# A change to a kernel

A Trainium2 kernel in Tile for eight cores. Each change is traced through the code before it is run; then its result is given, and at the end why.

## The kernel

This version passes the check below.

~~~python
from concourse import mybir
BF = mybir.dt.bfloat16
F16 = mybir.dt.float16
F32 = mybir.dt.float32
I32 = mybir.dt.int32
ALU = mybir.AluOpType
ACT = mybir.ActivationFunctionType
AX = mybir.AxisListType
def _tap(name, ap):
    pass
def input_shard_spec():
    return {"x": (("core_a", "core_b", "hbm"), None, None, None)}
def _compute(tc, ins, mine, sb, ps, done):
    nc = tc.nc
    V, S, G, T = nc.vector, nc.scalar, nc.gpsimd, nc.tensor
    def sbt(shape, dt, name):
        return sb.tile(shape, dt, name=name)
    x = ins["x"]
    cw4 = ins["L0_tok_conv_w"]
    cwh = cw4[:].rearrange("(h i) j s d -> h (i j) (s d)", h=2)
    X = sbt([128, 8 * 192], BF, "X")
    wt = sbt([128, 5, 2, 384], BF, "wt")
    wh = sbt([128, 2, 128], BF, "wh")
    Xr = sbt([128, 192], BF, "Xr")
    Xh = sbt([128, 4, 2, 64], BF, "Xh")
    warm = sbt([128, 512], BF, "warm")
    ident = sbt([128, 128], F32, "ident")
    tiny = sbt([128, 4], F32, "tiny")
    V.memset(ident[:], 1.0)
    V.memset(warm[:], 0.0)
    V.memset(tiny[:], -0.5)
    nhalf = tiny[:, 0:1]
    V.memset(wt[0:32, 4, 0, :], 0.0)
    V.memset(wt[96:128, 3, 1, :], 0.0)
    V.memset(wt[0:1, 2, :, :], 0.0)
    V.memset(wt[96:128, 1, :, :], 0.0)
    V.memset(wh[:], 0.0)
    V.memset(Xr[:], 0.0)
    V.memset(Xh[:], 0.0)
    V.memset(Xh[0:64, :, 0, 48:49], 1.0)
    xh = x[:].rearrange("b (p h i) w c -> h (b p) (i w c)", p=4, h=2)
    xrow = x[:].rearrange("b i w c -> (b i) (w c)")
    def cslice(rows, cols):
        return cwh[:, rows, cols].rearrange("h p f -> p h f")
    nc.sync.dma_start(out=X[0:64, :], in_=xh[0])
    nc.scalar.dma_start(out=X[64:128, :], in_=xh[1])
    nc.sync.dma_start(out=wt[:, 0, :, :], in_=cslice(slice(0, 128), slice(0, 384)))
    nc.scalar.dma_start(out=wt[0:112, 3, :, :], in_=cslice(slice(16, 128), slice(1152, 1536)))
    nc.sync.dma_start(out=wt[16:128, 4, :, :], in_=cslice(slice(0, 112), slice(1536, 1920)))
    nc.scalar.dma_start(out=wt[0:112, 1, :, :], in_=cslice(slice(1, 113), slice(384, 768)))
    nc.sync.dma_start(out=wt[16:128, 2, :, :], in_=cslice(slice(15, 127), slice(768, 1152)))
    nc.scalar.dma_start(out=wt[112:128, 3, 0, :], in_=cwh[1, 0:16, 1152:1536])
    nc.sync.dma_start(out=Xr[1:64, :], in_=xrow[15:15 + 16 * 63:16, :])
    nc.sync.dma_start(out=Xr[64:127, :], in_=xrow[16:16 + 16 * 63:16, :])
    nc.sync.dma_start(out=wt[0:16, 4, 1, :], in_=cwh[0, 112:128, 1536:1920])
    nc.sync.dma_start(out=wt[112:127, 1, :, :], in_=cslice(slice(113, 128), slice(384, 768)))
    nc.sync.dma_start(out=wt[1:16, 2, :, :], in_=cslice(slice(0, 15), slice(768, 1152)))
    qkvb = sbt([128, 3, 128], BF, "qkvb")
    nc.sync.dma_start(out=qkvb[:], in_=ins["L0_attn_w_qkv"][:].rearrange("(s o) i -> o s i", s=3))
    dwb = sbt([128, 128], BF, "dwb")
    nc.sync.dma_start(out=dwb[:], in_=ins["L0_tok_dense_w"][:])
    colb = sbt([128, 4], BF, "colb")
    for i, n in enumerate(("L0_tok_gamma", "L0_tok_beta", "L0_tok_dense_b")):
        nc.sync.dma_start(out=colb[:, i:i + 1], in_=ins[n][:].unsqueeze(1))
    wob = sbt([128, 128], BF, "wob")
    nc.sync.dma_start(out=wob[:], in_=ins["L0_attn_w_o"][:])
    wrb = sbt([128, 20], BF, "wrb")
    rbb = sbt([128, 20], BF, "rbb")
    w1 = sbt([128, 16, 512], BF, "w1")
    w3 = sbt([128, 16, 512], BF, "w3")
    w2 = sbt([128, 16, 512], BF, "w2")
    for q in range(4):
        e = slice(4 * q, 4 * q + 4)
        nc.sync.dma_start(out=w1[:, e, :], in_=ins["L0_ffn_W1"][e].rearrange("e p h -> p e h"))
        nc.sync.dma_start(out=w3[:, e, :], in_=ins["L0_ffn_W3"][e].rearrange("e p h -> p e h"))
        nc.sync.dma_start(out=w2[:, e, :], in_=ins["L0_ffn_W2"][e].rearrange("e (p k) d -> p e (k d)", k=4))
    S.activation(tiny[:, 1:2], tiny[:, 0:1], ACT.Exp)
    pi = sbt([128, 3], I32, "pi")
    G.iota(pi[:, 0:1], pattern=[[0, 1]], base=0, channel_multiplier=1)
    G.affine_select(out=ident[:], in_=ident[:], pattern=[[-1, 128]], compare_op=ALU.is_equal, fill=0.0, base=0, channel_multiplier=1)
    for h in range(2):
        nc.gpsimd.dma_start(out=wh[64:112, h, :], in_=cw4[15 * h, :, 9 + 3 * h:12 + 3 * h, :])
    for h in range(2):
        nc.gpsimd.dma_start(out=wh[0:24, h, :], in_=cw4[h * 8:h * 8 + 8, 0, 3:6, :])
        nc.gpsimd.dma_start(out=wh[24:48, h, :], in_=cw4[h * 8:h * 8 + 8, 15, 6:9, :])
    nc.gpsimd.dma_start(out=wh[48:49, 0, :], in_=ins["L0_tok_conv_b"][:].unsqueeze(0))
    hm = sbt([128, 8, 16], F16, "hm")
    G.memset(hm[:], 1.0)
    G.affine_select(out=hm[:], in_=hm[:], pattern=[[-16, 8], [0, 16]], compare_op=ALU.is_ge, fill=0.0, base=0, channel_multiplier=1)
    G.affine_select(out=hm[:], in_=hm[:], pattern=[[16, 8], [0, 16]], compare_op=ALU.is_ge, fill=0.0, base=15, channel_multiplier=-1)
    nc.gpsimd.dma_start(out=wrb[:, 0:4], in_=ins["L0_ffn_Wr"][:])
    nc.gpsimd.dma_start(out=wrb[:, 4:20].rearrange("d (g e) -> d g e", g=4), in_=ins["L0_ffn_Wgate"][:].rearrange("g d e -> d g e"))
    nc.gpsimd.dma_start(out=rbb[:, 0:4], in_=ins["L0_ffn_br"][:].unsqueeze(0).broadcast_to([128, 4]))
    nc.gpsimd.dma_start(out=rbb[:, 4:20], in_=ins["L0_ffn_bgate"][:].rearrange("g e -> (g e)").unsqueeze(0).broadcast_to([128, 16]))
    ox = sbt([128, 8 * 144], F16, "ox")
    vx = sbt([128, 2, 2, 8 * 144], F16, "vx")
    G.memset(ox[:], 0.0)
    G.memset(vx[:], 0.0)
    eul = sbt([128, 20], F32, "eul")
    G.memset(eul[:], 2.718281828459045)
    avg = sbt([128, 128], F32, "avg")
    G.memset(avg[:], 1.0 / 128)
    def win(ap):
        return ap.rearrange("p (h s) -> p h s", h=8)[:, :, 0:16]
    G.memset(win(ox[:]), 1.0)
    idb = sbt([128, 128], BF, "idb")
    V.tensor_copy(idb[:], ident[:])
    idh = sbt([128, 128], F16, "idh")
    pm = sbt([128, 4], F32, "pm")
    V.tensor_scalar(out=pi[:, 1:2], in0=pi[:, 0:1], scalar1=3, scalar2=None, op0=ALU.bitwise_and)
    V.tensor_scalar(out=pi[:, 2:3], in0=pi[:, 0:1], scalar1=15, scalar2=None, op0=ALU.bitwise_and)
    pf = sbt([128, 2], F32, "pf")
    V.tensor_copy(pf[:], pi[:, 1:3])
    V.tensor_scalar(out=pm[:, 0:1], in0=pf[:, 0:1], scalar1=0.5, scalar2=None, op0=ALU.is_gt)
    V.tensor_scalar(out=pm[:, 1:2], in0=pf[:, 0:1], scalar1=2.5, scalar2=None, op0=ALU.is_lt)
    V.tensor_scalar(out=pm[:, 2:3], in0=pf[:, 1:2], scalar1=14.5, scalar2=None, op0=ALU.is_lt)
    V.tensor_scalar(out=pm[:, 3:4], in0=pf[:, 1:2], scalar1=0.5, scalar2=None, op0=ALU.is_gt)
    wps = ps.tile([128, 512], F32, name="wps", tag="a")
    for _ in range(9):
        T.matmul(wps[:], warm[:, 0:128], warm[:], start=True, stop=True)
    X4 = X[:].rearrange("p (i w c) -> p i w c", i=8, w=64)
    Xp = sbt([128, 4, 3, 128], BF, "Xp")
    for c in (0, 1, 2):
        dst = Xp[:, :, c, :].rearrange("p x (i j) -> p i x j", i=8)
        src = X4[:, :, :, c].rearrange("p i (x j) -> p i x j", x=4)
        (S.copy if c == 2 else V.tensor_copy)(dst, src)
    xT = sbt([128, 4, 2, 256], BF, "xT")
    def flip(c, bank, eng):
        xp = ps.tile([128, 4, 2, 64], BF, name="xp", tag=bank)
        for px in range(4):
            src = Xp[:, px, c, :] if c < 3 else Xh[:, px].rearrange("p a k -> p (a k)")
            T.transpose(xp[:, px].rearrange("k h b -> k (h b)"), src, idb[:])
        dst = xT[:, c].rearrange("k h (b x) -> k x h b", x=4)
        (V.tensor_copy if eng is V else S.copy)(dst, xp[:])
    flip(0, "e", V)
    flip(1, "f", S)
    flip(2, "g", V)
    V.tensor_copy(Xh[:, 1:4, 0, 0:24].rearrange("p x (i c) -> p x i c", c=3), X4[:, :, 15:63:16, :].rearrange("p i w c -> p w i c"))
    V.tensor_copy(Xh[:, 0:3, 0, 24:48].rearrange("p x (i c) -> p x i c", c=3), X4[:, :, 16:64:16, :].rearrange("p i w c -> p w i c"))
    for r in range(2):
        pr = slice(64 * r, 64 * r + 64)
        V.tensor_scalar(
            out=Xh[pr, :, 1, 0:48], in0=Xr[pr, :].rearrange("p (x k) -> p x k", x=4),
            scalar1=pm[pr, r:r + 1], scalar2=None, op0=ALU.mult)
    for s in (1, 2):
        V.tensor_scalar(out=wt[:, s], in0=wt[:, s], scalar1=pm[:, s + 1:s + 2], scalar2=None, op0=ALU.mult)
    V.tensor_copy(idh[:], ident[:])
    order = [(s, kt) for s in (0, 3, 4, 1, 2) for kt in range(6)]
    ys_ = [ps.tile([128, 128], F32, name="y", tag="ah"[t]) for t in range(2)]
    def conv(t):
        ts = slice(t * 128, (t + 1) * 128)
        for n, (s, kt) in enumerate(order):
            T.matmul(ys_[t][:], xT[:, kt // 2, kt % 2, ts], wt[:, s, kt % 2, (kt // 2) * 128:(kt // 2) * 128 + 128], start=(n == 0), stop=False)
            if n == 17 and t == 0:
                flip(3, "e", S)
            if n % 6 == 5:
                yield 0.35
        for h in range(2):
            T.matmul(ys_[t][:], xT[:, 3, h, ts], wh[:, h, :], start=False, stop=(h == 1))
        yield 0.1
    col = sbt([128, 4], F32, "col")
    dw = sbt([128, 128], F32, "dw")
    voT = sbt([128, 2, 128], F32, "voT")
    wqm = sbt([128, 8, 128], BF, "wqm")
    A = sbt([128, 8, 128], BF, "A")
    wr = sbt([128, 20], F32, "wr")
    rb = sbt([128, 20], F32, "rb")
    wrc = sbt([128, 20], F32, "wrc")
    big = ps.tile([128, 2, 128], F32, name="big", tag="f")
    def setup():
        S.copy(dw[:], dwb[:])
        S.copy(col[:, 0:3], colb[:, 0:3])
        V.tensor_tensor(
            out=wqm[:], in0=qkvb[:, 0, :].unsqueeze(1).broadcast_to([128, 8, 128]),
            in1=hm[:, :, 0:1].to_broadcast([128, 8, 128]), op=ALU.mult)
        yield 1.0
        for g in range(2):
            ap_ = ps.tile([128, 4, 128], F32, name="ap_", tag="eg"[g])
            for h in range(4):
                T.matmul(ap_[:, h, :], wqm[:, 4 * g + h, :], qkvb[:, 1, :], start=True, stop=True)
            S.copy(A[:, 4 * g:4 * g + 4, :], ap_[:])
            yield 0.5
        wtp = ps.tile([128, 2, 128], BF, name="wtp", tag="e")
        T.transpose(wtp[:, 0, :], qkvb[:, 2, :], idb[:])
        T.transpose(wtp[:, 1, :], wob[:], idb[:])
        S.copy(voT[:], wtp[:])
        yield 0.5
        S.copy(wr[:], wrb[:])
        S.copy(rb[:], rbb[:])
        wmp = ps.tile([128, 20], F32, name="wmp", tag="e")
        T.matmul(wmp[:], avg[:], wr[:], start=True, stop=True)
        V.tensor_tensor(out=wrc[:], in0=wr[:], in1=wmp[:], op=ALU.subtract)
        T.matmul(big[:].rearrange("p t d -> p (t d)"), warm[:, 0:128], warm[:, 0:256], start=True, stop=False, skip_group_check=True)
        yield 0.1
    def rstd(dst, mvt, eps):
        vv = sb.tile([128, 1], F32, name="vv", bufs=4)
        V.tensor_scalar(out=vv[:], in0=mvt[:, 1:2], scalar1=eps, scalar2=None, op0=ALU.add)
        G.tensor_tensor(out=dst, in0=vv[:], in1=nhalf, op=ALU.pow)
    h2h = sbt([128, 2, 128], F16, "h2h")
    h2T = sbt([128, 256], F16, "h2T")
    tw = sbt([128, 2, 16], F32, "tw")
    def chain(t):
        def w(shape, name, dt=F32):
            return sb.tile([128] + shape, dt, name=name, bufs=2)
        def pst(k, shape, name, dt=F32):
            return ps.tile([128] + shape, dt, name=name, tag=("abcd" if t == 0 else "ghgh")[k])
        ts = slice(t * 128, (t + 1) * 128)
        y = ys_[t]
        def stats(mvt, src):
            st = w([6], "st")
            V.bn_stats(out=st[:], in_=src)
            yield 0.25
            V.bn_aggr(out=mvt, in_=st[:])
            yield 0.2
        mv = w([2], "mv")
        rs = w([1], "rs")
        yield from stats(mv[:], y[:])
        rstd(rs[:], mv, 1e-3)
        yield 0.95
        yn = w([128], "yn")
        V.tensor_scalar(out=yn[:], in0=y[:], scalar1=mv[:, 0:1], scalar2=rs[:], op0=ALU.subtract, op1=ALU.mult)
        _tap("yn%d" % t, yn[:])
        yield 0.5
        yp = pst(2, [128], "yp")
        T.transpose(yp[:], yn[:], ident[:])
        yield 0.3
        yT = w([128], "yT")
        V.tensor_scalar(out=yT[:], in0=yp[:], scalar1=col[:, 0:1], scalar2=col[:, 1:2], op0=ALU.mult, op1=ALU.add)
        yield 0.5
        hp = pst(1, [128], "hp")
        T.matmul(hp[:], dw[:], yT[:], start=True, stop=True)
        yield 0.4
        hT = w([128], "hT")
        hTb = w([128], "hTb", BF)
        V.tensor_scalar(out=hTb[:], in0=hp[:], scalar1=col[:, 2:3], scalar2=None, op0=ALU.add)
        S.activation(hT[:], hp[:], ACT.Identity, bias=col[:, 2:3], scale=1.0)
        _tap("hT%d" % t, hT[:])
        yield 0.4
        Zs = w([8, 8, 16], "Zs", BF)
        for g in range(2):
            zp = pst(3 - g, [4, 8, 16], "zp")
            for h in range(4):
                T.matmul(zp[:, h].rearrange("p i q -> p (i q)"), A[:, 4 * g + h, :], hTb[:], start=True, stop=True)
            (V.tensor_copy if g else S.copy)(Zs[:, :, 4 * g:4 * g + 4, :].rearrange("p i h q -> p h i q"), zp[:])
            yield 0.3
        vp = ps.tile([128, 128], F32, name="vp", tag="c" if t == 0 else "e")
        T.matmul(vp[:], hT[:], voT[:, 0, :], start=True, stop=True)
        yield 0.5
        vhi = win(vx[:, t, 0])
        vlo = win(vx[:, t, 1])
        vph = vp[:].rearrange("p (h v) -> p h v", h=8)
        sc = pst(3, [8, 16], "sc")
        for i in range(8):
            T.matmul(sc[:, i, :], Zs[:, i].rearrange("p h q -> p (h q)"), hTb[:, i * 16:(i + 1) * 16], start=True, stop=True)
        S.copy(vhi, vph)
        yield 0.3
        mx = w([8], "mx_")
        V.tensor_reduce(out=mx[:], in_=sc[:], axis=AX.X, op=ALU.max)
        yield 0.3
        sm_ = w([8, 16], "sm_")
        V.tensor_tensor(out=sm_[:], in0=sc[:], in1=mx[:].unsqueeze(2).broadcast_to([128, 8, 16]), op=ALU.subtract)
        yield 0.3
        pe = w([8, 16], "pe", F16)
        S.activation(pe[:], sm_[:], ACT.Exp, scale=0.25)
        V.tensor_tensor(out=vlo, in0=vph, in1=vhi, op=ALU.subtract)
        yield 0.3
        ptp = pst(2, [128], "ptp", F16)
        T.transpose(ptp[:], pe[:].rearrange("p i k -> p (i k)"), idh[:])
        yield 0.25
        pt = w([8, 16], "pt", F16)
        S.copy(pt[:], ptp[:].rearrange("p (h q) -> p h q", h=8))
        rr = pst(3, [3, 128], "rr")
        T.matmul(rr[:].rearrange("p t d -> p (t d)"), warm[:, 0:128], warm[:, 0:384], start=True, stop=False, skip_group_check=True)
        T.matmul(rr[:, 0, :], hT[:], ident[:], start=False, stop=False, skip_group_check=True)
        T.matmul(rr[:, 1, :], ident[:], hT[:], start=False, stop=False, skip_group_check=True)
        yield 0.35
        PT = w([8, 8, 16], "PT", F16)
        for g in range(2):
            V.tensor_tensor(
                out=PT[:, 4 * g:4 * g + 4], in0=pt[:, 4 * g:4 * g + 4, :].unsqueeze(2).broadcast_to([128, 4, 8, 16]),
                in1=hm[:].unsqueeze(1).broadcast_to([128, 4, 8, 16]), op=ALU.mult)
            yield 0.4
        cx = pst(0, [2, 128], "cx")
        for h in range(8):
            T.matmul(cx[:, 1, :], ox[:, h * 128:(h + 1) * 128], PT[:, h].rearrange("p i q -> p (i q)"), start=(h == 0), stop=(h == 7), skip_group_check=True)
        for h in range(8):
            for k in range(2):
                T.matmul(cx[:, 0, :], vx[:, t, k, h * 128:(h + 1) * 128], PT[:, h].rearrange("p i q -> p (i q)"), start=(h + k == 0), stop=(h == 7 and k == 1), skip_group_check=True)
        yield 0.7
        rz = w([128], "rz")
        V.reciprocal(rz[:], cx[:, 1, :])
        yield 0.8
        ct = w([128], "ct")
        V.tensor_tensor(out=ct[:], in0=cx[:, 0, :], in1=rz[:], op=ALU.mult)
        yield 0.4
        T.matmul(rr[:, 0, :], ct[:], voT[:, 1, :], start=False, stop=True, skip_group_check=True)
        T.matmul(rr[:, 1, :], voT[:, 1, :], ct[:], start=False, stop=True, skip_group_check=True)
        yield 0.4
        mv2 = w([2], "mv2")
        rs2 = w([1], "rs2")
        rT = w([128], "rT")
        S.copy(rT[:], rr[:, 1, :])
        yield from stats(mv2[:], rr[:, 0, :])
        rstd(rs2[:], mv2, 1e-5)
        T.matmul(rr[:, 2, 0:20], rT[:], wrc[:], start=False, stop=True, skip_group_check=True)
        yield 0.95
        V.tensor_scalar(out=h2h[:, t, :], in0=rr[:, 0, :], scalar1=mv2[:, 0:1], scalar2=rs2[:], op0=ALU.subtract, op1=ALU.mult)
        yield 0.35
        lg = w([5, 4], "lg")
        V.scalar_tensor_tensor(
            out=lg[:].rearrange("p g k -> p (g k)"), in0=rr[:, 2, 0:20], scalar=rs2[:], in1=rb[:], op0=ALU.mult, op1=ALU.add)
        _tap("lg%d" % t, lg[:].rearrange("p g k -> p (g k)"))
        h2p = pst(0, [128], "h2p", F16)
        T.transpose(h2p[:], h2h[:, t, :], idh[:])
        S.copy(h2T[:, ts], h2p[:])
        yield 0.15
        T.matmul(big[:, t, :], idh[:], h2h[:, t, :], start=False, stop=False, skip_group_check=True)
        if t == 0:
            start(ffn(), 0.1)
        def b4(ap):
            return ap.unsqueeze(2).broadcast_to([128, 5, 4])
        m1 = w([5], "m1")
        V.tensor_reduce(out=m1[:], in_=lg[:], axis=AX.X, op=ALU.max)
        yield 0.2
        Ls = w([5, 4], "Ls")
        V.tensor_tensor(out=Ls[:], in0=lg[:], in1=b4(m1[:]), op=ALU.subtract)
        yield 0.2
        ee = w([5, 4], "ee")
        i1 = w([5, 4], "i1")
        V.tensor_scalar(out=i1[:], in0=Ls[:], scalar1=0.0, scalar2=None, op0=ALU.is_ge)
        if t == 0:
            S.activation(ee[:], Ls[:], ACT.Exp)
            yield 0.3
        else:
            G.tensor_tensor(out=ee[:].rearrange("p g k -> p (g k)"), in0=eul[:], in1=Ls[:].rearrange("p g k -> p (g k)"), op=ALU.pow)
            yield 4.0
        e2 = w([5, 4], "e2")
        V.scalar_tensor_tensor(out=e2[:], in0=i1[:], scalar=-2.0, in1=ee[:], op0=ALU.mult, op1=ALU.add)
        sm = w([5], "sm")
        V.tensor_reduce(out=sm[:], in_=ee[:], axis=AX.X, op=ALU.add)
        yield 0.2
        m2 = w([5], "m2")
        V.tensor_reduce(out=m2[:], in_=e2[:], axis=AX.X, op=ALU.max)
        u = w([5], "u")
        V.tensor_scalar(out=u[:], in0=sm[:], scalar1=0.9, scalar2=-1.0, op0=ALU.mult, op1=ALU.add)
        q1 = w([5], "q1")
        V.tensor_scalar(out=q1[:], in0=sm[:], scalar1=1e-9, scalar2=1.0, op0=ALU.mult, op1=ALU.add)
        yield 0.2
        ac = w([5], "ac")
        V.tensor_tensor(out=ac[:], in0=u[:], in1=m2[:], op=ALU.is_ge)
        i2 = w([5, 4], "i2")
        V.tensor_tensor(out=i2[:], in0=e2[:], in1=b4(m2[:]), op=ALU.is_equal)
        yield 0.2
        m2a = w([5], "m2a")
        V.tensor_tensor(out=m2a[:], in0=ac[:], in1=m2[:], op=ALU.mult)
        yield 0.2
        den = w([5], "den")
        V.tensor_tensor(out=den[:], in0=m2a[:], in1=q1[:], op=ALU.add)
        a2 = w([5, 4], "a2")
        V.tensor_tensor(out=a2[:], in0=i2[:], in1=b4(m2a[:]), op=ALU.mult)
        yield 0.2
        rd = w([5], "rd")
        V.reciprocal(rd[:], den[:])
        a12 = w([5, 4], "a12")
        V.tensor_tensor(out=a12[:], in0=a2[:], in1=i1[:], op=ALU.add)
        yield 0.2
        aw = w([5, 4], "aw")
        V.tensor_tensor(out=aw[:], in0=a12[:], in1=b4(rd[:]), op=ALU.mult)
        yield 0.2
        V.scalar_tensor_tensor(
            out=tw[:, t, :].rearrange("p (g k) -> p g k", k=4), in0=aw[:, 1:5, :], scalar=0.5,
            in1=aw[:, 0, :].unsqueeze(2).broadcast_to([128, 4, 4]), op0=ALU.mult, op1=ALU.mult)
        _tap("tw%d" % t, tw[:, t, :])
        yield 0.1
    def ffn():
        ypb = ps.tile([128, 2, 128], F32, name="ypb", tag="e")
        h1, h3, sg, gg, yo = {}, {}, {}, {}, {}
        for n in range(37):
            if n < 32:
                t, e = divmod(n, 16)
                h1[n] = ps.tile([128, 4, 128], F32, name="h1", tag="ab"[n % 2])
                for k in range(4):
                    T.matmul(h1[n][:, k, :], w1[:, e, k::4], h2T[:, t * 128:t * 128 + 128], start=True, stop=True)
                sg[n] = sb.tile([128, 4, 128], BF, name="sg", bufs=4)
                S.activation(sg[n][:], h1[n][:], ACT.Silu)
            m = n - 1
            if 0 <= m < 32:
                t, e = divmod(m, 16)
                h3[m] = ps.tile([128, 4, 128], F32, name="h3", tag="cd"[m % 2])
                for k in range(4):
                    T.matmul(h3[m][:, k, :], w3[:, e, k::4], h2T[:, t * 128:t * 128 + 128], start=True, stop=True)
                gg[m] = sb.tile([128, 4, 128], BF, name="gg", bufs=4)
                V.tensor_tensor(out=gg[m][:], in0=h3[m][:], in1=sg[m][:], op=ALU.mult)
            m = n - 3
            if 0 <= m < 32:
                t, e = divmod(m, 16)
                for k in range(4):
                    T.matmul(ypb[:, m % 2, :], gg[m][:, k, :], w2[:, e, k * 128:(k + 1) * 128], start=(k == 0), stop=(k == 3), skip_group_check=True)
                yo[m] = sb.tile([128, 128], F16, name="yo", bufs=4)
                S.activation(yo[m][:], ypb[:, m % 2, :], ACT.Copy, scale=tw[:, t, e:e + 1])
            m = n - 4
            if 0 <= m < 32:
                t, e = divmod(m, 16)
                T.matmul(big[:, t, :], idh[:], yo[m][:], start=False, stop=(e == 15), skip_group_check=True)
                if e == 15:
                    start(last(t), 0.3)
            yield 0.72
    def last(t):
        st = sb.tile([128, 6], F32, name="st3", bufs=2)
        mv3 = sb.tile([128, 2], F32, name="mv3", bufs=2)
        rs3 = sb.tile([128, 1], F32, name="rs3", bufs=2)
        V.bn_stats(out=st[:], in_=big[:, t, :])
        yield 0.3
        V.bn_aggr(out=mv3[:], in_=st[:])
        yield 0.2
        rstd(rs3[:], mv3, 1e-5)
        yield 1.0
        V.tensor_scalar(out=mine[t][:], in0=big[:, t, :], scalar1=mv3[:, 0:1], scalar2=rs3[:], op0=ALU.subtract, op1=ALU.mult)
        done(t)
        yield 0.1
    queue = []
    def start(gen, delay):
        queue.append([now[0] + delay, len(queue), gen])
    now = [0.0]
    start(conv(0), 0.0)
    start(conv(1), 2.0)
    start(chain(0), 2.3)
    start(setup(), 2.5)
    start(chain(1), 4.9)
    while queue:
        item = min(queue, key=lambda q: (q[0], q[1]))
        now[0] = item[0]
        try:
            item[0] += next(item[2])
        except StopIteration:
            queue.remove(item)
def kernel(tc, ins, outs):
    nc = tc.nc
    o = outs[0][:].rearrange("(r t b) k f -> t (b k) r f", r=8, t=2)
    with tc.sbuf_pool(name="sbuf", bufs=1) as sb, tc.psum_pool(name="psum", bufs=1) as ps:
        mine = [sb.tile([128, 128], BF, name="mine%d" % t) for t in range(2)]
        every = [sb.tile([128, 8, 128], BF, name="every%d" % t) for t in range(2)]
        def done(t):
            with tc.collective(replica_groups=[list(range(8))], shared_outs=[every[t][:]], sems=1) as cc:
                (recv,) = cc.sems
                cc.remote_dma_broadcast_einops(every[t][:], mine[t][:], remote_sem=recv, repeat="R p f -> S p R f")
                cc.wait_inc(recv, 16, acquire=[every[t][:]])
            nc.sync.dma_start(out=o[t], in_=every[t][:])
        with tc.manual_schedule(engines={mybir.EngineType.PE, mybir.EngineType.Activation, mybir.EngineType.DVE}):
            _compute(tc, ins, mine, sb, ps, done)
~~~

## The check

Each version is built for the chip and then run in the instruction-level simulator with its race detector on. The run must end, and the outputs must be finite and agree with the reference within bounds. A version can fail by a data race, a semaphore race, a deadlock, NaN or inf, wrong values, a read of memory that it has not written, or a refusal by the build. The simulator fills memory that was never written with NaN and refuses most reads of bytes that still belong to an earlier tile. Tile gives a tile its slot at its first write; tiles of one tag take their slots in the order in which the code first writes them, while other ready work may be reordered; a deadlock over slots is found when the kernel is built. The race detector takes semaphore waits and drains, with what follows from them, as order. Queue order serves between TensorE's matmuls and transposes, except in the row-tile case below; on another engine it does not order a compute instruction's write after an earlier compute instruction's read, whatever the distance. It also counts as data races, when nothing orders them, two engines on one PSUM bank and 32-partition quadrant, reads included; two matmuls from different row tiles of one tiling mode into one bank and quadrant; and two Pool instructions in which different Q7 cores both read or both write the same 16 partitions, the cores being counted from each operand's start partition. A wait on an engine's compute instruction covers its earlier compute instructions. Most reads of SBUF or PSUM bytes last written under another tensor's name are refused, padding included.

## Change 1, to the kernel above

~~~diff
--- before.py
+++ after.py
@@ -23,21 +23,23 @@
     wh = sbt([128, 2, 128], BF, "wh")
     Xr = sbt([128, 192], BF, "Xr")
     Xh = sbt([128, 4, 2, 64], BF, "Xh")
-    warm = sbt([128, 512], BF, "warm")
+    warm = sbt([128, 128], BF, "warm")
     ident = sbt([128, 128], F32, "ident")
     tiny = sbt([128, 4], F32, "tiny")
     V.memset(ident[:], 1.0)
     V.memset(warm[:], 0.0)
+    V.memset(wt[96:128, 3, 1, :], 0.0)
+    V.memset(wt[0:32, 4, 0, :], 0.0)
+    V.memset(wt[96:128, 1, :, :], 0.0)
+    V.memset(wt[0:1, 2, :, :], 0.0)
+    V.memset(wh[:], 0.0)
+    V.memset(Xr[:], 0.0)
     V.memset(tiny[:], -0.5)
     nhalf = tiny[:, 0:1]
-    V.memset(wt[0:32, 4, 0, :], 0.0)
-    V.memset(wt[96:128, 3, 1, :], 0.0)
-    V.memset(wt[0:1, 2, :, :], 0.0)
-    V.memset(wt[96:128, 1, :, :], 0.0)
-    V.memset(wh[:], 0.0)
-    V.memset(Xr[:], 0.0)
     V.memset(Xh[:], 0.0)
     V.memset(Xh[0:64, :, 0, 48:49], 1.0)
+    def wide(n):
+        return warm[:].unsqueeze(1).broadcast_to([128, n, 128])
     xh = x[:].rearrange("b (p h i) w c -> h (b p) (i w c)", p=4, h=2)
     xrow = x[:].rearrange("b i w c -> (b i) (w c)")
     def cslice(rows, cols):
@@ -48,11 +50,9 @@
     nc.scalar.dma_start(out=wt[0:112, 3, :, :], in_=cslice(slice(16, 128), slice(1152, 1536)))
     nc.sync.dma_start(out=wt[16:128, 4, :, :], in_=cslice(slice(0, 112), slice(1536, 1920)))
     nc.scalar.dma_start(out=wt[0:112, 1, :, :], in_=cslice(slice(1, 113), slice(384, 768)))
+    nc.sync.dma_start(out=wt[112:128, 3, 0, :], in_=cwh[1, 0:16, 1152:1536])
+    nc.sync.dma_start(out=wt[0:16, 4, 1, :], in_=cwh[0, 112:128, 1536:1920])
     nc.sync.dma_start(out=wt[16:128, 2, :, :], in_=cslice(slice(15, 127), slice(768, 1152)))
-    nc.scalar.dma_start(out=wt[112:128, 3, 0, :], in_=cwh[1, 0:16, 1152:1536])
-    nc.sync.dma_start(out=Xr[1:64, :], in_=xrow[15:15 + 16 * 63:16, :])
-    nc.sync.dma_start(out=Xr[64:127, :], in_=xrow[16:16 + 16 * 63:16, :])
-    nc.sync.dma_start(out=wt[0:16, 4, 1, :], in_=cwh[0, 112:128, 1536:1920])
     nc.sync.dma_start(out=wt[112:127, 1, :, :], in_=cslice(slice(113, 128), slice(384, 768)))
     nc.sync.dma_start(out=wt[1:16, 2, :, :], in_=cslice(slice(0, 15), slice(768, 1152)))
     qkvb = sbt([128, 3, 128], BF, "qkvb")
@@ -65,7 +65,11 @@
     wob = sbt([128, 128], BF, "wob")
     nc.sync.dma_start(out=wob[:], in_=ins["L0_attn_w_o"][:])
     wrb = sbt([128, 20], BF, "wrb")
+    nc.sync.dma_start(out=wrb[:, 0:4], in_=ins["L0_ffn_Wr"][:])
+    nc.sync.dma_start(out=wrb[:, 4:20].rearrange("d (g e) -> d g e", g=4), in_=ins["L0_ffn_Wgate"][:].rearrange("g d e -> d g e"))
     rbb = sbt([128, 20], BF, "rbb")
+    nc.sync.dma_start(out=rbb[:, 0:4], in_=ins["L0_ffn_br"][:].unsqueeze(0).broadcast_to([128, 4]))
+    nc.sync.dma_start(out=rbb[:, 4:20], in_=ins["L0_ffn_bgate"][:].rearrange("g e -> (g e)").unsqueeze(0).broadcast_to([128, 16]))
     w1 = sbt([128, 16, 512], BF, "w1")
     w3 = sbt([128, 16, 512], BF, "w3")
     w2 = sbt([128, 16, 512], BF, "w2")
@@ -78,6 +82,8 @@
     pi = sbt([128, 3], I32, "pi")
     G.iota(pi[:, 0:1], pattern=[[0, 1]], base=0, channel_multiplier=1)
     G.affine_select(out=ident[:], in_=ident[:], pattern=[[-1, 128]], compare_op=ALU.is_equal, fill=0.0, base=0, channel_multiplier=1)
+    nc.gpsimd.dma_start(out=Xr[1:64, :], in_=xrow[15:15 + 16 * 63:16, :])
+    nc.gpsimd.dma_start(out=Xr[64:127, :], in_=xrow[16:16 + 16 * 63:16, :])
     for h in range(2):
         nc.gpsimd.dma_start(out=wh[64:112, h, :], in_=cw4[15 * h, :, 9 + 3 * h:12 + 3 * h, :])
     for h in range(2):
@@ -88,21 +94,17 @@
     G.memset(hm[:], 1.0)
     G.affine_select(out=hm[:], in_=hm[:], pattern=[[-16, 8], [0, 16]], compare_op=ALU.is_ge, fill=0.0, base=0, channel_multiplier=1)
     G.affine_select(out=hm[:], in_=hm[:], pattern=[[16, 8], [0, 16]], compare_op=ALU.is_ge, fill=0.0, base=15, channel_multiplier=-1)
-    nc.gpsimd.dma_start(out=wrb[:, 0:4], in_=ins["L0_ffn_Wr"][:])
-    nc.gpsimd.dma_start(out=wrb[:, 4:20].rearrange("d (g e) -> d g e", g=4), in_=ins["L0_ffn_Wgate"][:].rearrange("g d e -> d g e"))
-    nc.gpsimd.dma_start(out=rbb[:, 0:4], in_=ins["L0_ffn_br"][:].unsqueeze(0).broadcast_to([128, 4]))
-    nc.gpsimd.dma_start(out=rbb[:, 4:20], in_=ins["L0_ffn_bgate"][:].rearrange("g e -> (g e)").unsqueeze(0).broadcast_to([128, 16]))
-    ox = sbt([128, 8 * 144], F16, "ox")
-    vx = sbt([128, 2, 2, 8 * 144], F16, "vx")
+    avg = sbt([128, 128], F32, "avg")
+    G.memset(avg[:], 1.0 / 128)
+    ox = sbt([128, 4, 96], F16, "ox")
+    vx = sbt([128, 2, 2, 4, 96], F16, "vx")
     G.memset(ox[:], 0.0)
     G.memset(vx[:], 0.0)
-    eul = sbt([128, 20], F32, "eul")
-    G.memset(eul[:], 2.718281828459045)
-    avg = sbt([128, 128], F32, "avg")
-    G.memset(avg[:], 1.0 / 128)
-    def win(ap):
-        return ap.rearrange("p (h s) -> p h s", h=8)[:, :, 0:16]
-    G.memset(win(ox[:]), 1.0)
+    def cols(ap):
+        return ap.rearrange("p g (b r) -> p g b r", b=2)[:, :, :, 0:16]
+    def win(ap, h):
+        return ap[:, h // 2, 32 * (h % 2):32 * (h % 2) + 32]
+    G.memset(cols(ox[:]), 1.0)
     idb = sbt([128, 128], BF, "idb")
     V.tensor_copy(idb[:], ident[:])
     idh = sbt([128, 128], F16, "idh")
@@ -116,8 +118,8 @@
     V.tensor_scalar(out=pm[:, 2:3], in0=pf[:, 1:2], scalar1=14.5, scalar2=None, op0=ALU.is_lt)
     V.tensor_scalar(out=pm[:, 3:4], in0=pf[:, 1:2], scalar1=0.5, scalar2=None, op0=ALU.is_gt)
     wps = ps.tile([128, 512], F32, name="wps", tag="a")
-    for _ in range(9):
-        T.matmul(wps[:], warm[:, 0:128], warm[:], start=True, stop=True)
+    for _ in range(7):
+        T.matmul(wps[:], warm[:], wide(4), start=True, stop=True)
     X4 = X[:].rearrange("p (i w c) -> p i w c", i=8, w=64)
     Xp = sbt([128, 4, 3, 128], BF, "Xp")
     for c in (0, 1, 2):
@@ -147,16 +149,17 @@
     V.tensor_copy(idh[:], ident[:])
     order = [(s, kt) for s in (0, 3, 4, 1, 2) for kt in range(6)]
     ys_ = [ps.tile([128, 128], F32, name="y", tag="ah"[t]) for t in range(2)]
-    def conv(t):
-        ts = slice(t * 128, (t + 1) * 128)
+    def conv():
         for n, (s, kt) in enumerate(order):
-            T.matmul(ys_[t][:], xT[:, kt // 2, kt % 2, ts], wt[:, s, kt % 2, (kt // 2) * 128:(kt // 2) * 128 + 128], start=(n == 0), stop=False)
-            if n == 17 and t == 0:
-                flip(3, "e", S)
-            if n % 6 == 5:
-                yield 0.35
-        for h in range(2):
-            T.matmul(ys_[t][:], xT[:, 3, h, ts], wh[:, h, :], start=False, stop=(h == 1))
+            if n % 6 == 0:
+                for t in range(2):
+                    for (s_, k_) in order[n:n + 6]:
+                        T.matmul(ys_[t][:], xT[:, k_ // 2, k_ % 2, t * 128:t * 128 + 128], wt[:, s_, k_ % 2, (k_ // 2) * 128:(k_ // 2) * 128 + 128], start=(n == 0 and k_ == 0), stop=False)
+                if n == 6:
+                    flip(3, "e", S)
+        for t in range(2):
+            for h in range(2):
+                T.matmul(ys_[t][:], xT[:, 3, h, t * 128:t * 128 + 128], wh[:, h, :], start=False, stop=(h == 1))
         yield 0.1
     col = sbt([128, 4], F32, "col")
     dw = sbt([128, 128], F32, "dw")
@@ -166,13 +169,17 @@
     wr = sbt([128, 20], F32, "wr")
     rb = sbt([128, 20], F32, "rb")
     wrc = sbt([128, 20], F32, "wrc")
-    big = ps.tile([128, 2, 128], F32, name="big", tag="f")
+    big = sbt([128, 2, 128], F32, "big")
+    hmf = sbt([128, 8], F32, "hmf")
     def setup():
+        V.tensor_copy(hmf[:], hm[:, :, 0])
         S.copy(dw[:], dwb[:])
         S.copy(col[:, 0:3], colb[:, 0:3])
-        V.tensor_tensor(
-            out=wqm[:], in0=qkvb[:, 0, :].unsqueeze(1).broadcast_to([128, 8, 128]),
-            in1=hm[:, :, 0:1].to_broadcast([128, 8, 128]), op=ALU.mult)
+        for h in range(8):
+            if h % 2:
+                S.activation(wqm[:, h, :], qkvb[:, 0, :], ACT.Copy, scale=hmf[:, h:h + 1])
+            else:
+                V.tensor_scalar(out=wqm[:, h, :], in0=qkvb[:, 0, :], scalar1=hmf[:, h:h + 1], scalar2=None, op0=ALU.mult)
         yield 1.0
         for g in range(2):
             ap_ = ps.tile([128, 4, 128], F32, name="ap_", tag="eg"[g])
@@ -190,7 +197,6 @@
         wmp = ps.tile([128, 20], F32, name="wmp", tag="e")
         T.matmul(wmp[:], avg[:], wr[:], start=True, stop=True)
         V.tensor_tensor(out=wrc[:], in0=wr[:], in1=wmp[:], op=ALU.subtract)
-        T.matmul(big[:].rearrange("p t d -> p (t d)"), warm[:, 0:128], warm[:, 0:256], start=True, stop=False, skip_group_check=True)
         yield 0.1
     def rstd(dst, mvt, eps):
         vv = sb.tile([128, 1], F32, name="vv", bufs=4)
@@ -199,6 +205,7 @@
     h2h = sbt([128, 2, 128], F16, "h2h")
     h2T = sbt([128, 256], F16, "h2T")
     tw = sbt([128, 2, 16], F32, "tw")
+    routed = set()
     def chain(t):
         def w(shape, name, dt=F32):
             return sb.tile([128] + shape, dt, name=name, bufs=2)
@@ -246,9 +253,9 @@
         vp = ps.tile([128, 128], F32, name="vp", tag="c" if t == 0 else "e")
         T.matmul(vp[:], hT[:], voT[:, 0, :], start=True, stop=True)
         yield 0.5
-        vhi = win(vx[:, t, 0])
-        vlo = win(vx[:, t, 1])
-        vph = vp[:].rearrange("p (h v) -> p h v", h=8)
+        vhi = cols(vx[:, t, 0])
+        vlo = cols(vx[:, t, 1])
+        vph = vp[:].rearrange("p (g b v) -> p g b v", g=4, b=2)
         sc = pst(3, [8, 16], "sc")
         for i in range(8):
             T.matmul(sc[:, i, :], Zs[:, i].rearrange("p h q -> p (h q)"), hTb[:, i * 16:(i + 1) * 16], start=True, stop=True)
@@ -263,6 +270,8 @@
         pe = w([8, 16], "pe", F16)
         S.activation(pe[:], sm_[:], ACT.Exp, scale=0.25)
         V.tensor_tensor(out=vlo, in0=vph, in1=vhi, op=ALU.subtract)
+        if t == 1:
+            S.activation(tiny[:, 2:3], tiny[:, 0:1], ACT.Silu)
         yield 0.3
         ptp = pst(2, [128], "ptp", F16)
         T.transpose(ptp[:], pe[:].rearrange("p i k -> p (i k)"), idh[:])
@@ -270,7 +279,7 @@
         pt = w([8, 16], "pt", F16)
         S.copy(pt[:], ptp[:].rearrange("p (h q) -> p h q", h=8))
         rr = pst(3, [3, 128], "rr")
-        T.matmul(rr[:].rearrange("p t d -> p (t d)"), warm[:, 0:128], warm[:, 0:384], start=True, stop=False, skip_group_check=True)
+        T.matmul(rr[:], warm[:], wide(3), start=True, stop=False, skip_group_check=True)
         T.matmul(rr[:, 0, :], hT[:], ident[:], start=False, stop=False, skip_group_check=True)
         T.matmul(rr[:, 1, :], ident[:], hT[:], start=False, stop=False, skip_group_check=True)
         yield 0.35
@@ -282,10 +291,12 @@
             yield 0.4
         cx = pst(0, [2, 128], "cx")
         for h in range(8):
-            T.matmul(cx[:, 1, :], ox[:, h * 128:(h + 1) * 128], PT[:, h].rearrange("p i q -> p (i q)"), start=(h == 0), stop=(h == 7), skip_group_check=True)
+            r = slice(32 * (h // 2), 32 * (h // 2) + 32)
+            T.matmul(cx[r, 1, :], win(ox[:], h), PT[:, h].rearrange("p i q -> p (i q)"), start=(h % 2 == 0), stop=(h % 2 == 1), skip_group_check=True, tile_position=(0, r.start))
         for h in range(8):
+            r = slice(32 * (h // 2), 32 * (h // 2) + 32)
             for k in range(2):
-                T.matmul(cx[:, 0, :], vx[:, t, k, h * 128:(h + 1) * 128], PT[:, h].rearrange("p i q -> p (i q)"), start=(h + k == 0), stop=(h == 7 and k == 1), skip_group_check=True)
+                T.matmul(cx[r, 0, :], win(vx[:, t, k], h), PT[:, h].rearrange("p i q -> p (i q)"), start=(h % 2 + k == 0), stop=(h % 2 + k == 2), skip_group_check=True, tile_position=(0, r.start))
         yield 0.7
         rz = w([128], "rz")
         V.reciprocal(rz[:], cx[:, 1, :])
@@ -314,7 +325,6 @@
         T.transpose(h2p[:], h2h[:, t, :], idh[:])
         S.copy(h2T[:, ts], h2p[:])
         yield 0.15
-        T.matmul(big[:, t, :], idh[:], h2h[:, t, :], start=False, stop=False, skip_group_check=True)
         if t == 0:
             start(ffn(), 0.1)
         def b4(ap):
@@ -328,12 +338,17 @@
         ee = w([5, 4], "ee")
         i1 = w([5, 4], "i1")
         V.tensor_scalar(out=i1[:], in0=Ls[:], scalar1=0.0, scalar2=None, op0=ALU.is_ge)
-        if t == 0:
-            S.activation(ee[:], Ls[:], ACT.Exp)
-            yield 0.3
-        else:
-            G.tensor_tensor(out=ee[:].rearrange("p g k -> p (g k)"), in0=eul[:], in1=Ls[:].rearrange("p g k -> p (g k)"), op=ALU.pow)
-            yield 4.0
+        th = w([5, 4], "th")
+        S.activation(th[:], Ls[:], ACT.Tanh, scale=0.5)
+        yield 0.3
+        dn = w([5, 4], "dn")
+        V.tensor_scalar(out=dn[:], in0=th[:], scalar1=-1.0, scalar2=1.0, op0=ALU.mult, op1=ALU.add)
+        yield 0.2
+        rdn = w([5, 4], "rdn")
+        V.reciprocal(rdn[:], dn[:])
+        yield 0.2
+        V.scalar_tensor_tensor(out=ee[:], in0=th[:], scalar=1.0, in1=rdn[:], op0=ALU.add, op1=ALU.mult)
+        yield 0.2
         e2 = w([5, 4], "e2")
         V.scalar_tensor_tensor(out=e2[:], in0=i1[:], scalar=-2.0, in1=ee[:], op0=ALU.mult, op1=ALU.add)
         sm = w([5], "sm")
@@ -370,6 +385,7 @@
         V.scalar_tensor_tensor(
             out=tw[:, t, :].rearrange("p (g k) -> p g k", k=4), in0=aw[:, 1:5, :], scalar=0.5,
             in1=aw[:, 0, :].unsqueeze(2).broadcast_to([128, 4, 4]), op0=ALU.mult, op1=ALU.mult)
+        routed.add(t)
         _tap("tw%d" % t, tw[:, t, :])
         yield 0.1
     def ffn():
@@ -396,15 +412,17 @@
                 t, e = divmod(m, 16)
                 for k in range(4):
                     T.matmul(ypb[:, m % 2, :], gg[m][:, k, :], w2[:, e, k * 128:(k + 1) * 128], start=(k == 0), stop=(k == 3), skip_group_check=True)
-                yo[m] = sb.tile([128, 128], F16, name="yo", bufs=4)
+                while t not in routed:
+                    yield 0.1
+                yo[m] = sb.tile([128, 128], F16, name="yo", bufs=6)
                 S.activation(yo[m][:], ypb[:, m % 2, :], ACT.Copy, scale=tw[:, t, e:e + 1])
             m = n - 4
             if 0 <= m < 32:
                 t, e = divmod(m, 16)
-                T.matmul(big[:, t, :], idh[:], yo[m][:], start=False, stop=(e == 15), skip_group_check=True)
+                G.tensor_tensor(out=big[:, t, :], in0=h2h[:, t, :] if e == 0 else big[:, t, :], in1=yo[m][:], op=ALU.add)
                 if e == 15:
                     start(last(t), 0.3)
-            yield 0.72
+            yield 0.8
     def last(t):
         st = sb.tile([128, 6], F32, name="st3", bufs=2)
         mv3 = sb.tile([128, 2], F32, name="mv3", bufs=2)
@@ -422,11 +440,10 @@
     def start(gen, delay):
         queue.append([now[0] + delay, len(queue), gen])
     now = [0.0]
-    start(conv(0), 0.0)
-    start(conv(1), 2.0)
-    start(chain(0), 2.3)
-    start(setup(), 2.5)
-    start(chain(1), 4.9)
+    start(conv(), 0.0)
+    start(chain(0), 0.2)
+    start(setup(), 0.35)
+    start(chain(1), 0.5)
     while queue:
         item = min(queue, key=lambda q: (q[0], q[1]))
         now[0] = item[0]
~~~

### Trace

1. Hunks in order.
 - `warm` shrinks to [128,128]; the memsets are reordered; `wide(n)` is a broadcast view of it.
 - DMA queues: two `wt` pieces, `wrb` and `rbb` go to sync; `Xr` goes to gpsimd.
 - `avg` is filled earlier and `eul` is gone; `ox` and `vx` become groups of 96 columns, with `cols` and a new `win`.
 - Seven warm matmuls instead of nine; `conv` does both t in one step, banks a and h, with flip 3 at n==6 (bank e).
 - `big` moves from PSUM f to SBUF; `hmf` is new; `wqm` is built head by head.
 - A Silu preload writes `tiny[:, 2:3]`; `rr` is opened with `wide(3)`; `cx` uses column tiles.
 - exp is taken through tanh; `routed` guards `tw`; Pool adds into `big`; the start times change.

2. Memsets and DMAs. Does any zeroed piece lose its zero? `wt[96:128, 1]` is zeroed, then DMAs fill 0:112 and 112:127, so row 127 stays zero. `wt[0:1, 2]` is zeroed, with fills 16:128 and 1:16. `wt[:,3]` gets 0:112, then 112:128 of half 0; half 1 of 112:128 stays zero. `wt[:,4]` mirrors this. Every memset precedes its DMAs in the code, and Tile orders the overlap. `Xr` rows 0 and 127 stay zero.

3. Do the moved `wrb`/`rbb` loads need a cast that only SWDGE does? The Trainium skill's DMA page ties casts to GpSimd. The input dtypes are not printed, but every other weight reaches a BF tile through sync, `colb` from gamma and beta included. The printed lines give no reason for a different dtype here. Each is a plain copy.

4. Warm matmuls: `T.matmul(wps[:], warm[:], wide(4), ...)`. Output is [128,512], moving operand [128,4,128] with step 0: 512 columns, one bank. The counts agree although the ranks differ; the printed lines show no check on rank. `rr[:]` with `wide(3)` is 384 columns on both sides.

5. `conv`. At n=0, t=0 the inner loop runs order[0:6], k_=0..5; `start=(n == 0 and k_ == 0)` is true once. t=1 gets its own start in bank h. At n=6 six matmuls per t come without start, then flip 3; at n=24 the last six, and then two each for `wh`, stop at h==1. All 30 taps run once per t. Flip 3 reads `Xh`, whose V copies and `Xr` products come earlier in code; bank e's flip 0 was copied by V before. `Xr` now waits on Pool DMAs, which depend on V memsets and nothing on PE, so no cycle.

6. Slots under the new times. Could a tag's new tile be written before the old tile's last reader in the in-order queues? Chain 0 runs: yn 1.6, yp 2.1, hp 2.9, hT 3.3, zp 3.7 and 4.0, vp 4.3, sc 4.8, sm_ 5.4, vlo 5.7, ptp 6.0, rr 6.25, cx 7.4, ct 8.9, h2h 11.1, lg and h2p 11.45, ffn 11.7. Chain 1 is 0.3 later. Setup: wqm 0.35, ap_ 1.35 (e) and 1.85 (g), wtp 2.35, wmp 2.85.
 - a: y0 last read 1.6, cx 7.4 to 8.9, h2p 11.45, h1 11.7.
 - c: yp, zp, vp until 5.7, ptp 6.0, h3 12.5.
 - d: zp, sc until 5.4, rr 6.25 to 11.45, h3 at 13.3.
 - e: wmp 2.85, vp of t=1 from 4.6 to 6.0, ypb after 11.7.
 - g: ap_ 1.85, yp 2.4 read 2.7, zp 4.3, ptp 6.3, cx 7.7.
 - h: y1 read 1.9, hp 3.2 read 3.6, zp 4.0, sc 5.1 to 5.7, rr 6.55.
 No lifetime crosses the next first write.

7. Setup results before use: `col` at 0.35 against yT 2.4; `dw` 0.35 against hp 2.9; `A` 1.85 against zp 3.7; `voT` 2.35 against vp 4.3; `wrc` 2.85 against 10.15. `hmf` is written by `V.tensor_copy(hmf[:], hm[:, :, 0])` before S and V read it; column 0 of head h is the 0/1 mask, the same factor as before.

8. `ox`/`vx` layout. (b r) with 96 columns gives r=48; `cols` picks 0:16 and 48:64. `win` for even h is 0:32, data in the first 16; for odd h it is 32:64, data in the last 16. Head h therefore lands on partitions 32·(h//2)+16·(h%2) = 16h, the former place. The remaining columns inside the windows are zeros from the G memsets.

9. Column tiles in `cx`. For h=0: rows 0:32, start; h=1 adds. h=6: rows 96:128, start; h=7 stops. Can one start destroy another group? The Trainium skill's PSUM page says first_mm clears bits over the bank and only the quadrants written, leaving data. The ones group of a quadrant is finished before `cx[r, 0, :]` starts (h even, k=0). The stop at h%2+k==2 is h odd, k=1. All four tiles have row 0, so no row-tile conflict. The skill's TensorE page permits output starts 0/32/64/96 equal to the column tile, which `tile_position=(0, r.start)` matches. All 128 partitions of both halves are written before `V.reciprocal`.

10. Tanh form. Ls≤0, th in (-1,0], dn=1-th≥1, so no division by zero; (th+1)/dn equals exp(Ls). At Ls=0, th=0 and ee=1, so e2=-1 as before. Loss near th=-1 is about 1e-7 absolute; an accepted second choice has weight above about 0.05·sm, so a false tie there is unlikely.

11. FFN guard. n=3 falls at 14.1; chain 0 adds to `routed` at 14.3, so ffn yields a few times and then reads `tw`. m=16 comes long after 14.6. No endless loop: chain 1 does not depend on ffn.

12. `big` on Pool: e==0 writes from `h2h`, later e read `big` and `yo`, all in SBUF, output F32. Every operand starts at partition 0, so each Q7 core keeps its 16 partitions, and Tile adds the waits. `yo` has 6 slots; add m depends only on yo[m] and add m-1, or for e==0 on yo[m] and `h2h`. `last(t)` reads `big[:, t, :]` behind e==15. The removed seeding matmul was the zero plus `h2h`, now in the e==0 add.

13. `tiny[:, 2:3]` is disjoint from `nhalf`; SBUF shrinks by more (`vx`, `ox`, `warm`) than `big` and the extra `yo` add.

14. The riskiest new access is the column-tiled write of `cx`, closed by the quadrant rule in step 9. The rank of `wide(4)` and the tile position are the remaining build risks. The forecast is a pass.

Verdict before the run: it passes the check (chance of passing: 79 in 100).

### Result

The version passed the check.

## Why change 1 passed

A near version read memory that it had not written, or went out of bounds:

~~~text
concourse.bass_interp.WorkerFailure: Worker process crashed during simulation: 1 (exit code 1), 2 (exit code 1), 3 (exit code 1), 4 (exit code 1), 5 (exit code 1), 6 (exit code 1), 7 (exit code 1), 8 (exit code 1)
Worker 1 raised RuntimeError: Attempt to read data for sbuf tensor tw_255 (id: 50) accessed memory that's uninitialized
(The other workers' errors are in this exception's `raised`, and on stderr.)
~~~

From that version to this one:

~~~diff
--- before.py
+++ after.py
@@ -206,4 +206,5 @@
     h2T = sbt([128, 256], F16, "h2T")
     tw = sbt([128, 2, 16], F32, "tw")
+    routed = set()
     def chain(t):
         def w(shape, name, dt=F32):
@@ -385,4 +386,5 @@
             out=tw[:, t, :].rearrange("p (g k) -> p g k", k=4), in0=aw[:, 1:5, :], scalar=0.5,
             in1=aw[:, 0, :].unsqueeze(2).broadcast_to([128, 4, 4]), op0=ALU.mult, op1=ALU.mult)
+        routed.add(t)
         _tap("tw%d" % t, tw[:, t, :])
         yield 0.1
@@ -411,4 +413,6 @@
                 for k in range(4):
                     T.matmul(ypb[:, m % 2, :], gg[m][:, k, :], w2[:, e, k * 128:(k + 1) * 128], start=(k == 0), stop=(k == 3), skip_group_check=True)
+                while t not in routed:
+                    yield 0.1
                 yo[m] = sb.tile([128, 128], F16, name="yo", bufs=6)
                 S.activation(yo[m][:], ypb[:, m % 2, :], ACT.Copy, scale=tw[:, t, e:e + 1])
~~~

The lines that differ guard the read of `tw` in `ffn()`. PE, Activation and DVE stand under `tc.manual_schedule`, and the generators' yields decide in which order the code is written. The added `th`, `dn` and `rdn` steps delay `tw`. Counted from `start(ffn(), 0.1)`, the old chain 0 reached its `tw` write at 2.1 and `ffn()` first read it at 0.1 + 3·0.72 = 2.26. Now the write is at 2.7, and the unguarded read would be at 0.1 + 3·0.8 = 2.5. On the trace's clock that is 14.3 against 14.1.

`while t not in routed:` with `routed.add(t)` keeps it right: the scaled Copy into `yo[m]` is written only after the DVE write of `tw[:, t, :]`, so Tile sees a producer. The near version lacks exactly these lines, and its message names `tw_255` as uninitialized; by the count, the only read written too early is that of `tw[:, t, e:e + 1]` for t=0, e=0, since the next falls at 0.1 + 4·0.8 = 3.3. The deciding rule comes from the code and the message: a read written before its producer has no write to wait for.

The `cx` tiles also hold: one start clears written-bits only in its own bank and quadrant, and each quadrant's ones group ends before its values group starts. Step 9 gives the rule and the order.

On a chip. No chip run of this version is shown, and a pass in the simulator leaves that open.

The trace in hindsight. Step 11 decided it: 14.1 against 14.3 is right, and `ffn()` yields until `routed` holds 0. The final step instead named `cx` as the riskiest access, while the near run shows the `tw` read to be the place that breaks. Two details are false, and neither bears on the result. Step 1 says that two `wt` pieces go to sync, but `wt[0:16, 4, 1, :]` was on `nc.sync` before and only `wt[112:128, 3, 0, :]` changes queue. Step 3 says that every other weight reaches a BF tile through sync, but `L0_tok_conv_b` is loaded into `wh` by `nc.gpsimd` alone. Step 3 also rested on input dtypes that are not printed, and step 4 on an unprinted rank check; the pass settles both for the build, along with the tile position.

To carry over. When a generator-ordered kernel lengthens a producer's steps or changes a consumer's yields, recompute both times at the first read, and look for a guard that puts the write first in the code.
